# A change to a kernel

A Trainium2 kernel in raw Bass for eight cores. Each change is traced through the code before it is run; then its result is given, and at the end why.

## The inputs

The reference program's inputs, by name, type and shape, before any split over the cores:

~~~text
x: float32 [64, 128, 128]
ctx_1024: float32 [64, 120, 128]
_lenS2: int32 [64]
L0_attn_wq: float32 [128, 128]
L0_attn_wk: float32 [128, 128]
L0_attn_wv: float32 [128, 128]
L0_attn_out_w: float32 [128, 128]
L0_attn_out_b: float32 [128]
L0_xattn_W: float32 [128, 128]
L0_xattn_b: float32 [128]
L0_ffn_router_w: float32 [16, 128]
L0_ffn_bias: float32 [16]
L0_ffn_gate_w: float32 [16, 128, 128]
L0_ffn_up_w: float32 [16, 128, 128]
L0_ffn_down_w: float32 [16, 128, 128]
L0_ffn_sh_gate_w: float32 [128, 256]
L0_ffn_sh_up_w: float32 [128, 256]
L0_ffn_sh_down_w: float32 [256, 128]
~~~

## The kernel

This version passes the check below. Parts that the changes do not touch are left out, as marked.

~~~python
from contextlib import ExitStack
import concourse.bass as bass
from concourse import mybir
F32 = mybir.dt.float32
F32R = mybir.dt.float32r
BF16 = mybir.dt.bfloat16
I32 = mybir.dt.int32
ALU = mybir.AluOpType
ACT = mybir.ActivationFunctionType
AX = mybir.AxisListType
CORES = 8
BATCH, SEQ, DM = 64 // CORES, 128, 128
KEYS = 120
HEADS, HD = 16, 8
NB = 4
W = NB * SEQ
CHUNKS = BATCH // NB
QB = 2
QW = QB * SEQ
QUARTERS = BATCH // QB
QUARTER_UNITS = QB * 4
HU = 4
UB = HEADS // HU
UNITS = BATCH * UB
EXPERTS, GROUPS, PICKED_GROUPS, PICKED = 16, 4, 2, 4
EPG = EXPERTS // GROUPS
SHARED = 2
ALL_E = EXPERTS + SHARED
TILE = 128 // HU
VC = HD + 1
PAIRS = [(0, 0), (0, 1), (1, 0), (1, 1), (0, 2), (2, 0)]
PARTS = 3
MASK_ROWS = SEQ // 2
ROW_GROUPS = len(PAIRS) + 1
BIAS_GROUP = len(PAIRS)
ROWS = MASK_ROWS + ROW_GROUPS * HD
FILLS = 2
EPS = 1e-5
ROUTE_SCALE = 2.5
XSCALE = float(DM) ** -0.5
SENTINEL, TAKEN = -3e38, 3e38
NEG = -1.0e13
EXPERT_ORDER = [EXPERTS, *range(EXPERTS), EXPERTS + 1]
WARM = 15
BUFFERS = 3
BY_CHOICE = 4
FIRST_Q, FIRST_K = 384, 256
THIRDS = 3
PIECES = 3
def steps(table):
    return [(name, int(i)) for name, i in (step.split(".") for step in table.split())]
TENSOR_ORDER = steps("""
# ... lines 53 to 62 left out
VECTOR_ORDER = steps("""
# ... lines 64 to 70 left out
SCALAR_ORDER = steps("""
# ... lines 72 to 79 left out
POOL_ORDER = steps("""
# ... lines 81 to 87 left out
SECOND = [i >= ALL_E and i % 2 for i in range(CHUNKS * ALL_E)]
def count(name, order, step):
    return sum(done == name for done, _ in order[:order.index(step)])
class Signals:
    def __init__(self, nc, ctx):
        def sem(name):
            return ctx.enter_context(nc.semaphore(name))
# ... lines 95 to 108 left out
        self.s_ps, self.mx_ok, self.t_ps = sem("s_ps"), sem("mx_ok"), sem("t_ps")
        self.mt_ps, self.nm_hi, self.nm_ok, self.nm_in = sem("mt_ps"), sem("nm_hi"), sem("nm_ok"), [sem(f"nm_in{g}") for g in range(2)]
        self.p_ok, self.pv_ps = sem("p_ok"), sem("pv_ps")
# ... lines 112 to 119 left out
        self.r_ps, self.r_ok, self.comb_ok = sem("r_ps"), sem("r_ok"), sem("comb_ok")
        self.h_ps, self.u_ps, self.th_ok, self.a_ok = sem("h_ps"), sem("u_ps"), sem("th_ok"), sem("a_ok")
        self.g_ok, self.y_ps, self.ys_ok, self.acc_ok, self.out_ok = sem("g_ok"), sem("y_ps"), sem("ys_ok"), sem("acc_ok"), sem("out_ok")
        self.dve_step, self.len_ok, self.twice_ok, self.eps_ok, self.rs_ok, self.of_head_ok, self.mk_ok, self.last_ok = sem("dve_step"), sem("len_ok"), sem("twice_ok"), sem("eps_ok"), sem("rs_ok"), sem("of_head_ok"), sem("mk_ok"), sem("last_ok")
Q_COLS = ("ident", "wq", "wqs", "cosq", "sinq")
K_COLS = ("wk", "wks", "cosk", "sink", "wv")
LATE_COLS = ("wo", "wx", "rw", "kpos", "qpos", "before_g", "of_high")
WIDTH = {"rw": EXPERTS, "kpos": KEYS, "qpos": 1, "of_high": 1, "before_g": GROUPS * GROUPS}
def columns(tile, names):
    parts, at = [], 0
    for name in names:
        parts.append(tile[:, at:at + WIDTH.get(name, 128)])
        at += WIDTH.get(name, 128)
    return parts
def width(names):
    return sum(WIDTH.get(name, 128) for name in names)
def decoder(nc, x, ctxT, lens, q_side, k_side, late, rows, gate, up, down, mask_rows, bias_rows, out):
# ... lines 137 to 139 left out
    with ctx:
        def sb(name, shape, dt=F32):
            return ctx.enter_context(nc.sbuf_tensor(name, shape, dt))
        def ps(name):
            return ctx.enter_context(nc.psum_tensor(name, [128, W], F32))
# ... lines 145 to 152 left out
        with nc.sbuf_tensor("gate_raw", [DM, ALL_E, 128], F32) as gate_raw, nc.sbuf_tensor("up_raw", [DM, ALL_E, 128], F32) as up_raw:
            pass
        gate_l, up_l = sb("gate_l", [DM, ALL_E, 128], F32R), sb("up_l", [DM, ALL_E, 128], F32R)
        gate_h, up_h = sb("gate_h", [DM, ALL_E, 128], F32R), sb("up_h", [DM, ALL_E, 128], F32R)
        w_d = sb("w_d", [128, ALL_E, DM])
        mhalf, mone = sb("mhalf", [128, QB]), sb("mone", [128, 1])
        xl = sb("xl", [SEQ, BATCH, DM])
        xb = xl
        stats1, mv1 = sb("stats1", [128, 2, QB, 6]), sb("mv1", [128, 2, QB, 2])
        rstd1 = sb("rstd1", [128, 2, QB])
        xn1, xn1T = sb("xn1", [SEQ, NB, DM]), sb("xn1T", [DM, CHUNKS, W])
        rope_b = sb("rope_b", [128, QW])
        qr, kr = sb("qr", [128, W]), sb("kr", [128, W])
        split = sb("split", [128, 2, 2 * PARTS, QW], BF16)
        stack_sb = [sb(f"stacks{c}", [128, HEADS, 2, QW], BF16) for c in range(BUFFERS)]
        stacks = [stack_sb[h % BUFFERS] for h in range(QUARTERS)]
        Qs, Ks = [t[:, :, 0] for t in stacks], [t[:, :, 1] for t in stacks]
        mask_sb = sb("mask_sb", [MASK_ROWS, 2, SEQ], BF16)
        Vs = sb("Vs", [SEQ, CHUNKS, NB, HEADS, VC])
        mx = sb("mx", [128, 2, 2 * HEADS])
        high = sb("high", [2 * HEADS, 2, SEQ], BF16)
        nm = sb("nm", [128, 2, SEQ], BF16)
        of_head = sb("of_head", [128, HEADS], BF16)
        PT = sb("PT", [128, 2, W])
        ctxs = sb("ctxs", [DM, BATCH, KEYS])
        len_i, len_f = sb("len_i", [128, BATCH], I32), sb("len_f", [128, BATCH])
        kmask, qmask = sb("kmask", [128, BATCH, KEYS]), sb("qmask", [128, BATCH])
        VWs = sb("VWs", [KEYS, CHUNKS, W])
        Uc = sb("Uc", [128, W])
        rsum, at, atT = sb("rsum", [128, 2, HEADS]), sb("at", [SEQ, 2, DM]), sb("atT", [DM, 2, SEQ])
        x1, xw = sb("x1", [SEQ, BATCH, DM]), sb("xw", [SEQ, BATCH, DM])
        x2 = xw
        stats, mv, rstd = sb("stats", [128, 2, 6]), sb("mv", [128, 2, 2]), sb("rstd", [128, 2])
        xn2, xn2T = sb("xn2", [SEQ, 2, DM]), sb("xn2T", [DM, 2, SEQ])
        sm, sd, smax = sb("sm", [SEQ, 2, KEYS]), sb("sd", [SEQ, 2, KEYS]), sb("smax", [128, 2])
        P2, P2T = sb("P2", [SEQ, 2, KEYS]), sb("P2T", [KEYS, 2, SEQ])
        sum2, rsum2 = sb("sum2", [128, 2]), sb("rsum2", [128, 2])
        xn3 = x1
        x3T = xn1
        x3h, x3l = sb("x3h", [DM, CHUNKS, W], F32R), sb("x3l", [DM, CHUNKS, W], F32R)
        rth, rex = sb("rth", [128, NB, EXPERTS]), sb("rex", [128, NB, EXPERTS])
        score = sb("score", [128, NB, EXPERTS])
        choice, picked = sb("choice", [128, NB, EXPERTS + PICKED]), sb("picked", [128, NB, EXPERTS + PICKED])
        top = sb("top", [128, NB, 2 * PICKED])
        comb = sb("comb", [128, CHUNKS, NB, EXPERTS])
        top_a, top_b = sb("top_a", [128, NB, GROUPS, 2]), sb("top_b", [128, NB, GROUPS, 2])
        gsum, gsec, glow = (sb(n, [128, NB, GROUPS]) for n in ("gsum", "gsec", "glow"))
        grank, gsel, gfill = (sb(n, [128, NB, GROUPS]) for n in ("grank", "gsel", "gfill"))
        gcmp, geq = sb("gcmp", [128, NB, GROUPS, GROUPS]), sb("geq", [128, NB, GROUPS, GROUPS])
        tsum, trec = sb("tsum", [128, NB]), sb("trec", [128, NB])
        th = sb("th", [128, 2, W])
        gb = xn1T
        act_a = th
        yw = [t[:, :].rearrange("p (b d) -> p b d", b=NB) for t in (qr, kr)]
        pS, pT, pV, pX0, pX1, pH, pU, pY = (ps(n) for n in ("pS", "pT", "pV", "pX0", "pX1", "pH", "pU", "pY"))
        pX = (pX0, pX1)
        R_BANK = (pY,) * (CHUNKS - 1) + (pX[(BATCH - 1) % 2],)
        H_BANK, U_BANK, Y_BANK = (pH, pS), (pU, pT), (pY, pV)
        M_BANK = (pX1, pX1, pX1, pY) + (pV,) * (BATCH - 4)
        def third(i):
            return slice(i % THIRDS * ALL_E // THIRDS, (i % THIRDS + 1) * ALL_E // THIRDS)
        def before(e):
            same = [k for k in range(e) if SECOND[k] == SECOND[e]]
            return same[-1] if same else None
        s = Signals(nc, ctx)
        block = ctx.enter_context(nc.Block())
        STACKED = [16 * (len(PAIRS) + int(h < BUFFERS)) for h in range(QUARTERS)]
        def group_rows(g):
            first = MASK_ROWS + g
            return slice(first, first + ROW_GROUPS * (HD - 1) + 1, ROW_GROUPS)
        def half(h):
            return slice(h % 2 * QW, (h % 2 + 1) * QW)
        def pair(h):
            return slice(h % 2 * QB, (h % 2 + 1) * QB)
        def quarter(h):
            return slice(h * QB, (h + 1) * QB)
        def parts(h, k, p):
            return split[:, h % 2, PARTS + p if k else PARTS - 1 - p, :]
        def max_T(b):
            return M_BANK[b][0:2 * HEADS, 0:SEQ]
        def fill(engine_copy, h, k, part):
            heads = slice(part * HEADS // FILLS, (part + 1) * HEADS // FILLS)
            dst = stacks[h][0:MASK_ROWS, heads, k].rearrange("p h (b t) -> p h b t", b=QB)
            src = mask_sb[:, k, :].unsqueeze(1).unsqueeze(1).broadcast_to([MASK_ROWS, HEADS // FILLS, QB, SEQ])
            engine_copy(dst, src).then_inc(s.filled[h], 1)
        def fill_at(engine_copy, i):
            fill(engine_copy, i // (2 * FILLS), i // FILLS % 2, i % FILLS)
        @block.sync
        def _(sp):
            def bias(h):
                sp.dma_start(stacks[h][group_rows(BIAS_GROUP)], bias_rows).then_inc(s.stack_in[h], 16)
            def stack(h):
                if h >= BUFFERS:
                    sp.wait_ge(s.t_ps, (h - BUFFERS + 1) * QUARTER_UNITS)
                for (q, k), q_ok, k_ok in zip(PAIRS, (s.q0_ok, s.q0_ok, s.q1_ok, s.q1_ok, s.q0_ok, s.q2_ok), (s.k0_ok, s.k1_ok, s.k0_ok, s.k1_ok, s.k2_ok, s.k0_ok)):
                    sp.wait_ge(q_ok, h + 1)
                    sp.wait_ge(k_ok, h + 1)
                    two = split[:, h % 2, PARTS - 1 - q:PARTS + k + 1:k + q + 1, :]
                    sp.dma_start(stacks[h][group_rows(PAIRS.index((q, k)))], two).then_inc(s.stack_in[h], 16)
            def load(h):
                sp.dma_start(xl[:, quarter(h), :], x_c[h]).then_inc(s.x_in[h], 16)
            load(0)
            sp.dma_start(mask_sb[:, :, :], mask_rows).then_inc(s.mask_in, 16)
            load(1)
            sp.dma_start(q_sb[:, FIRST_Q:], q_side[:, FIRST_Q:]).then_inc(s.qb_in, 16)
            sp.dma_start(k_sb[:, FIRST_K:], k_side[:, FIRST_K:]).then_inc(s.kb_in, 16)
            bias(0)
            load(2)
            load(3)
            sp.dma_start(len_i[:, :], lens.unsqueeze(0).broadcast_to([128, BATCH])).then_inc(s.c_in, 16)
            sp.dma_start(ctxs[:, :, :], ctxT.rearrange("b d k -> d b k")).then_inc(s.c_in, 16)
            sp.dma_start(late_sb[:, :], late).then_inc(s.late_in, 16)
            stack(0)
            bias(1)
            sp.dma_start(rows_sb[:, :], rows.unsqueeze(0).broadcast_to([128, rows.shape[0]])).then_inc(s.rows_in, 16)
            stack(1)
            bias(2)
            sp.dma_start(gate_raw[:, :, :], gate).then_inc(s.gate_in, 16)
            stack(2)
            sp.dma_start(up_raw[:, :, :], up).then_inc(s.up_in, 16)
            stack(3)
            sp.dma_start(w_d[:, :, :], down).then_inc(s.down_in, 16)
            sp.wait_ge(s.acc_ok, 2 * ALL_E)
            sp.dma_start(out_c[0], x2[:, 0:NB, :]).then_inc(s.out_ok, 16)
            sp.wait_ge(s.last_ok, 1)
            sp.dma_start(out_c[1][:, 0:QB], x2[:, NB:NB + QB, :]).then_inc(s.out_ok, 16)
            sp.wait_ge(s.out_ok, 16 * (CHUNKS + 1))
        @block.gpsimd
        def _(pool):
# ... lines 282 to 284 left out
            sums = [0]
            def rstd_of(dst, var, signal, added=False):
                if not added:
                    sums[0] += 1
                    pool.tensor_scalar(var, var, EPS, None, ALU.add).then_inc(s.eps_ok, 1)
                    pool.wait_ge(s.eps_ok, sums[0])
                pool.tensor_tensor(dst, var, mhalf[:, 0:var.shape[1]], ALU.pow).then_inc(signal, 1)
            for step, i in POOL_ORDER:
# ... lines 293 to 305 left out
                if step == "XK":
                    pool.wait_ge(s.qa_in, 16)
                    pool.wait_ge(s.cleared, 7)
                    pool.tensor_tensor(of_head[0:2 * HEADS, :], idf[0:2 * HEADS, 0:HEADS], idf[0:2 * HEADS, HEADS:2 * HEADS], ALU.add).then_inc(s.of_head_ok, 1)
                if step == "A3":
                    pool.wait_ge(s.q0_ok, h + 1)
# ... lines 312 to 315 left out
                if step == "XB":
                    if h == 0:
                        pool.wait_ge(s.rows_in, 16)
                    pool.wait_ge(s.xn1_ok, h + 1)
                    pool.tensor_tensor(xb[:, quarter(h)], xl[:, quarter(h)], bo_b.unsqueeze(1).broadcast_to([128, QB, DM]), ALU.add).then_inc(s.xb_ok, 1)
                if step == "MK":
                    if i == 0:
# ... lines 323 to 325 left out
                        pool.wait_ge(s.len_ok, 1)
                        pool.tensor_scalar(qmask[:, :], len_f[:, :], qpos, NEG, ALU.is_le, ALU.mult).then_inc(s.len_ok, 1)
                        pool.wait_ge(s.len_ok, 2)
                    pool.tensor_scalar(kmask[:, i, :], kpos, len_f[:, i:i + 1], qmask[:, i:i + 1], ALU.is_ge, ALU.mult).then_inc(s.mk_ok, 1)
                if step == "M":
                    pool.wait_ge(s.mx_ok, (i + 1) * UB)
                    if i >= 2:
                        pool.wait_ge(s.mt_ps, i - 1)
                    pool.tensor_copy(mx[:, g, HEADS:], mx[:, g, 0:HEADS]).then_inc(s.twice_ok, 1)
                if step == "W":
# ... lines 336 to 339 left out
                    pool.wait_ge(s.high_ok, w + 1)
                    pool.tensor_tensor(lo[:, piece, :], raw[:, piece, :], hi[:, piece, :].bitcast(F32), ALU.subtract).then_inc(s.low_ok, 1)
                if step == "N2":
                    pool.wait_ge(s.var2_ok, i + 1)
                    rstd_of(rstd[:, g:g + 1], mv[:, g, 1:2], s.rstd2_ok)
                if step == "XW":
                    if i == 0:
                        pool.wait_ge(s.rows_in, 16)
                    pool.wait_ge(s.x1_ok, i + 1)
                    pool.tensor_tensor(xw[:, i, :], x1[:, i, :], bx_b, ALU.add).then_inc(s.xw_ok, 1)
                if step == "C6":
                    pool.wait_ge(s.p2_ok, i + 1)
# ... lines 352 to 355 left out
                if step == "F":
# ... lines 357 to 363 left out
                    so_far = x2[:, m * NB + p * QB:m * NB + (p + 1) * QB, :]
                    pool.tensor_tensor(so_far, yw[e % 2][:, p * QB:(p + 1) * QB], so_far, ALU.add).then_inc(s.acc_ok, 1)
        @block.scalar
        def _(act):
            def copy(dst, src, signal):
                act.activation(dst, src, ACT.Copy).then_inc(signal, 1)
            act.dma_start(q_sb[:, 0:FIRST_Q], q_side[:, 0:FIRST_Q]).then_inc(s.qa_in, 16)
            act.dma_start(k_sb[:, 0:FIRST_K], k_side[:, 0:FIRST_K]).then_inc(s.ka_in, 16)
            for step, i in SCALAR_ORDER:
# ... lines 373 to 398 left out
                if step == "VW":
                    act.wait_ge(s.vw_ps, c + 1)
                    copy(VWs[:, c], pX0[0:KEYS, :], s.vw_ok)
                if step == "M":
                    act.wait_ge(s.mt_ps, i + 1)
                    act.activation(high[:, g, :], max_T(i), ACT.Copy, scale=-1.0).then_inc(s.nm_hi, 1)
                if step == "MD":
                    act.wait_ge(s.nm_ok, i + 1)
                    h, seq = i // QB, slice(g * SEQ, (g + 1) * SEQ)
                    first = MASK_ROWS + (HD - 2) * ROW_GROUPS + BIAS_GROUP
                    act.dma_start(Qs[h][first:first + ROW_GROUPS + 1:ROW_GROUPS, :, seq], nm[0:2 * HEADS, g, :]).then_inc(s.nm_in[g], 16)
                if step == "T":
                    act.wait_ge(s.t_ps, i + 1)
                    if i >= 2:
                        act.wait_ge(s.pv_ps, i - 1)
                    act.activation(PT[:, i % 2, :], pT[:, :], ACT.Exp).then_inc(s.p_ok, 1)
                if step == "U":
                    act.wait_ge(s.pv_ps, (i + 1) * UB)
                    if i > 0:
                        act.wait_ge(s.c1_ps, i)
                    copy(Uc[:, :], pV[:, :], s.uc_ok)
                if step == "C2":
                    act.wait_ge(s.c2_ps, i + 1)
                    copy(atT[:, g], pX[g][:, 0:SEQ], s.atT_ok)
                if step == "C4":
                    act.wait_ge(s.c4_ps, i + 1)
                    copy(xn2T[:, g], pX[g][:, 0:SEQ], s.xn2T_ok)
                if step == "P2":
                    act.wait_ge(s.sd_ok, i + 1)
                    act.activation(P2[:, g], sm[:, g], ACT.Exp, bias=smax[:, g:g + 1], scale=-1.0, accum_out=sum2[:, g:g + 1]).then_inc(s.p2_ok, 1)
                if step == "C6":
                    act.wait_ge(s.c6_ps, i + 1)
                    copy(P2T[:, g], pX[g][0:KEYS, 0:SEQ], s.p2T_ok)
                if step == "W":
                    raw_in, raw, hi = ((s.gate_in, gate_raw, gate_h), (s.up_in, up_raw, up_h))[i // THIRDS]
                    if i % THIRDS == 0:
                        act.wait_ge(raw_in, 16)
                    copy(hi[:, third(i), :], raw[:, third(i), :], s.high_ok)
                if step == "L3":
                    bank = R_BANK[c]
                    act.wait_ge(s.x3_ps, c + 1)
                    copy(x3h[:, c], bank[:, :], s.x3T_ok)
                    copy(x3T[:, :, :].rearrange("p b t -> p (b t)"), bank[:, :], s.x3T_ok)
                if step == "R":
                    act.wait_ge(s.r_ps, c + 1)
                    logits = R_BANK[c][:, 0:NB * EXPERTS].rearrange("p (b e) -> p b e", b=NB)
                    act.activation(rth[:, :, :], logits, ACT.Tanh, scale=0.5).then_inc(s.r_ok, 1)
                    act.activation(rex[:, :, :], logits, ACT.Exp, scale=-1.0).then_inc(s.r_ok, 1)
                if step == "E":
                    act.wait_ge(s.h_ps, i + 1)
                    if i >= 2:
                        act.wait_ge(s.g_ok, i - 1)
                    act.activation(th[:, i % 2, :], H_BANK[SECOND[i]][:, :], ACT.Tanh, scale=0.5).then_inc(s.th_ok, 1)
                if step == "F":
                    m, place = divmod(i, ALL_E)
                    e, bank = EXPERT_ORDER[place], Y_BANK[SECOND[i]]
                    act.wait_ge(s.y_ps, i + 1)
                    if i == 0:
                        act.wait_ge(s.q2_ok, QUARTERS)
                        act.wait_ge(s.k2_ok, QUARTERS)
                    if i >= 2:
                        act.wait_ge(s.acc_ok, 2 * (i - 1))
                    if place == 1:
                        act.wait_ge(s.comb_ok, m + 1)
                    if e < EXPERTS:
                        for q in range(NB):
                            last = act.activation(yw[i % 2][:, q, :], bank[:, q * SEQ:(q + 1) * SEQ], ACT.Copy, scale=comb[:, m, q, e:e + 1])
                    else:
                        last = act.activation((qr, kr)[i % 2][:, :], bank[:, :], ACT.Copy)
                    last.then_inc(s.ys_ok, 1)
            act.wait_ge(s.last_ok, 2)
            act.dma_start(out_c[1][:, QB:NB], x2[:, NB + QB:2 * NB, :]).then_inc(s.out_ok, 16)
        @block.vector
        def _(dve):
            steps = [0]
            def link(ins):
                steps[0] += 1
                ins.then_inc(s.dve_step, 1)
                dve.wait_ge(s.dve_step, steps[0])
            def moments(src, st, mean_var, signal, add=False):
                rows_n = src.shape[1]
                for q in range(rows_n):
                    last = dve.bn_stats(st[:, q, :], src[:, q, :])
                link(last)
                for q in range(rows_n):
                    last = dve.bn_aggr(mean_var[:, q, :], st[:, q, :])
                if add:
                    link(last)
                    last = dve.tensor_scalar(mean_var[:, :, 1], mean_var[:, :, 1], EPS, None, ALU.add)
                last.then_inc(signal, 1)
            def normalise(dst, src, mean_var, dev, signal):
                for q in range(src.shape[1]):
                    last = dve.tensor_scalar(dst[:, q, :], src[:, q, :], mean_var[:, q, 0:1], dev[:, q:q + 1], ALU.subtract, ALU.mult)
                last.then_inc(signal, 1)
            def by_batch(tile):
                return tile.unsqueeze(1).broadcast_to([128, QB, SEQ])
            for step, i in VECTOR_ORDER:
                c, g, h = i, i % 2, i
                one = slice(g, g + 1)
                if step == "FL":
                    dve.wait_ge(s.mask_in, 16)
                    fill_at(dve.tensor_copy, i)
                if step == "A0":
                    dve.wait_ge(s.x_in[h], 16)
                    if h >= 2:
                        dve.wait_ge(s.xn1_ok, h - 1)
                    moments(xl[:, quarter(h)], stats1[:, g], mv1[:, g], s.var1_ok, add=h == 0)
                if step == "N1":
                    dve.wait_ge(s.rstd1_ok, h + 1)
# ... lines 508 to 510 left out
                if step in ("AQ", "AK"):
# ... lines 512 to 520 left out
                    for name, done in (("AQ", s.rq_ok), ("AK", s.rk_ok)):
                        if count(name, VECTOR_ORDER, (step, i)):
                            dve.wait_ge(done, count(name, VECTOR_ORDER, (step, i)))
                    link(dve.tensor_tensor(three[1], three[3], by_batch(sin), ALU.mult))
                    dve.tensor_tensor(r[:, half(h)], r[:, half(h)], rope_b[:, :], ALU.add).then_inc((s.rq_ok, s.rk_ok)[k], 1)
                if step == "A3":
                    dve.wait_ge(s.k0_ok, h + 1)
# ... lines 528 to 532 left out
                if step == "S":
                    b, u = divmod(i, UB)
                    dve.wait_ge(s.s_ps, i + 1)
                    if u == 0 and b >= 2:
                        dve.wait_ge(s.mt_ps, b - 1)
                    dve.reduce_max(mx[:, b % 2, u * HU:(u + 1) * HU], pS[:, :].rearrange("p (j k) -> p j k", j=HU), AX.X).then_inc(s.mx_ok, 1)
                if step == "M":
                    dve.wait_ge(s.nm_hi, i + 1)
# ... lines 541 to 544 left out
                    elif i >= 2:
                        dve.wait_ge(s.t_ps, (i - 1) * UB)
                    dve.scalar_tensor_tensor(nm[0:2 * HEADS, g, :], high[:, g, :], of_high, max_T(i), ALU.mult, ALU.subtract).then_inc(s.nm_ok, 1)
                if step == "C1":
                    dve.wait_ge(s.c1_ps, i + 1)
                    heads = pX[g][:, :].rearrange("p (h d) -> p h d", d=TILE)
                    link(dve.reciprocal(rsum[:, g, :], heads[:, :, HD]))
                    dve.tensor_tensor(at[:, g].rearrange("p (h d) -> p h d", d=HD), heads[:, :, 0:HD],
                                      rsum[:, g, :].unsqueeze(2).broadcast_to([128, HEADS, HD]), ALU.mult).then_inc(s.at_ok, 1)
                if step == "C3":
                    dve.wait_ge(s.c3_ps, i + 1)
                    dve.wait_ge(s.xb_ok, i // QB + 1)
                    dve.tensor_tensor(x1[:, i, :], pX[g][:, 0:DM], xb[:, i, :], ALU.add).then_inc(s.x1_ok, 1)
                    if i >= 2:
                        dve.wait_ge(s.xn3_ok, i - 1)
# ... lines 560 to 567 left out
                if step == "C5":
                    dve.wait_ge(s.c5_ps, i + 1)
                    dve.wait_ge(s.mk_ok, i + 1)
                    dve.tensor_tensor_reduce(sm[:, g], pX[g][:, 0:KEYS], kmask[:, i, :], -XSCALE, TAKEN, ALU.add, ALU.min, smax[:, one]).then_inc(s.sd_ok, 1)
                if step == "C7":
                    dve.wait_ge(s.c7_ps, i + 1)
                    dve.wait_ge(s.xw_ok, i + 1)
                    dve.wait_ge(s.rs_ok, i + 1)
                    dve.scalar_tensor_tensor(x2[:, i, :], pX[g][:, 0:DM], rsum2[:, one], xw[:, i, :], ALU.mult, ALU.add).then_inc(s.x2_ok, 1)
                    dve.wait_ge(s.x2_ok, i + 1)
                    moments(x2[:, i:i + 1, :], stats[:, one], mv[:, one], s.var3_ok)
                if step == "L3":
                    dve.wait_ge(s.x3T_ok, 2 * c + 2)
                    dve.tensor_tensor(x3l[:, c], x3T[:, :, :].rearrange("p b t -> p (b t)"), x3h[:, c].bitcast(F32), ALU.subtract).then_inc(s.x3_ok, 1)
                if step[0] == "K":
                    chosen = choice[:, :, 0:EXPERTS]
                if step == "K0":
                    dve.wait_ge(s.r_ok, 2 * c + 2)
                    if c == 0:
                        dve.wait_ge(s.cleared, 5)
                    dve.tensor_scalar(rth[:, :, :], rth[:, :, :], 0.5, 0.5, ALU.mult, ALU.add)
                    link(dve.tensor_scalar(rex[:, :, :], rex[:, :, :], 1.0, None, ALU.add))
                    dve.reciprocal(score[:, :, :], rex[:, :, :])
                    link(dve.tensor_tensor(chosen, rth[:, :, :], rb_b.unsqueeze(1).broadcast_to([128, NB, EXPERTS]), ALU.add))
                if step == "K1":
                    pairs = chosen.rearrange("p b (g t u) -> p b g t u", g=GROUPS, u=2)
# ... lines 594 to 598 left out
                    link(dve.tensor_tensor(gsec[:, :, :], gsec[:, :, :], glow[:, :, :], ALU.max))
                    link(dve.tensor_tensor(gsum[:, :, :], gsum[:, :, :], gsec[:, :, :], ALU.add))
                if step == "K2":
                    shape = [128, NB, GROUPS, GROUPS]
                    mine, other = gsum[:, :, :].unsqueeze(3).broadcast_to(shape), gsum[:, :, :].unsqueeze(2).broadcast_to(shape)
                    earlier = bef_g.rearrange("p (a b) -> p a b", a=GROUPS).unsqueeze(1).broadcast_to(shape)
                    dve.tensor_tensor(gcmp[:, :, :, :], other, mine, ALU.is_gt)
                    link(dve.tensor_tensor(geq[:, :, :, :], other, mine, ALU.is_equal))
                    link(dve.tensor_tensor(geq[:, :, :, :], geq[:, :, :, :], earlier, ALU.mult))
                    link(dve.tensor_tensor(gcmp[:, :, :, :], gcmp[:, :, :, :], geq[:, :, :, :], ALU.add))
                    link(dve.reduce_sum(grank[:, :, :], gcmp[:, :, :, :], AX.X))
                    dve.tensor_scalar(gsel[:, :, :], grank[:, :, :], float(PICKED_GROUPS), None, ALU.is_lt)
                    link(dve.tensor_scalar(gfill[:, :, :], grank[:, :, :], float(PICKED_GROUPS), -1.0, ALU.is_ge, ALU.mult))
                    members = chosen.rearrange("p b (g u) -> p b g u", g=GROUPS)
                    for of_group, op in ((gsel, ALU.mult), (gfill, ALU.add)):
                        link(dve.tensor_tensor(members, members, of_group[:, :, :].unsqueeze(3).broadcast_to([128, NB, GROUPS, EPG]), op))
                if step == "K3":
                    for q in range(NB):
                        last = dve.max(top[:, q, :], choice[:, q, 0:EXPERTS])
                    link(last)
                    link(dve.memset(top[:, :, PICKED:], SENTINEL))
                    for q in range(NB):
                        last = dve.match_replace(picked[:, q, :], top[:, q, :], choice[:, q, :], TAKEN)
                    link(last)
                    link(dve.scalar_tensor_tensor(score[:, :, :], picked[:, :, 0:EXPERTS], TAKEN, score[:, :, :], ALU.is_equal, ALU.mult))
                    link(dve.reduce_sum(tsum[:, :], score[:, :, :], AX.X))
                    link(dve.tensor_scalar(tsum[:, :], tsum[:, :], 1e-20, None, ALU.add))
                    link(dve.reciprocal(trec[:, :], tsum[:, :]))
                    dve.scalar_tensor_tensor(comb[:, c], score[:, :, :], ROUTE_SCALE, trec[:, :].unsqueeze(2).broadcast_to([128, NB, EXPERTS]),
                                             ALU.mult, ALU.mult).then_inc(s.comb_ok, 1)
                if step == "E":
                    dve.wait_ge(s.th_ok, i + 1)
                    dve.scalar_tensor_tensor(act_a[:, i % 2, :], th[:, i % 2, :], 1.0, H_BANK[SECOND[i]][:, :], ALU.add, ALU.mult).then_inc(s.a_ok, 1)
                    dve.wait_ge(s.a_ok, i + 1)
                    dve.wait_ge(s.u_ps, i + 1)
                    if i >= 2:
                        dve.wait_ge(s.y_ps, i - 1)
                    dve.scalar_tensor_tensor(gb[:, i % 2, :], act_a[:, i % 2, :], 0.5, U_BANK[SECOND[i]][:, :], ALU.mult, ALU.mult).then_inc(s.g_ok, 1)
                if step == "F":
                    dve.wait_ge(s.y_ps, i + 1)
                    for p in range(2):
                        dve.wait_ge(s.acc_ok, 2 * (i - 1) + p + 1)
                        half_of = x2[:, i // ALL_E * NB + p * QB:i // ALL_E * NB + (p + 1) * QB, :]
                        y = Y_BANK[SECOND[i]][:, p * QW:(p + 1) * QW].rearrange("p (b d) -> p b d", b=QB)
                        dve.tensor_tensor(half_of, y, half_of, ALU.add).then_inc(s.last_ok, 1)
        @block.tensor
        def _(pe):
            def transpose(dst, src):
                return pe.transpose(dst, src, idf)
            pe.wait_ge(s.cleared, 1)
            def warm(bank, n, cols):
                for _ in range(n):
                    pe.matmul(bank[:, 0:cols].rearrange("p (j k) -> p j k", k=128), ones_r[:, :], ones_r[:, :].unsqueeze(1).broadcast_to([128, cols // 128, 128]),
                              start=True, stop=True)
            warm(pV, WARM, W)
            roped = False
            for nth, (step, i) in enumerate(TENSOR_ORDER):
                if step == "KW":
                    if TENSOR_ORDER.index(("V", 0)) > nth:
                        warm(pV, i, QW)
                    else:
                        if not roped:
                            pe.wait_ge(s.rq_ok, QUARTERS)
                            roped = True
                        warm(pU, i, QW)
                    continue
                c, g = i, i % 2
                b, u = i // UB, i % UB
                seq, h = slice(b % QB * SEQ, (b % QB + 1) * SEQ), i
                if step == "A1":
                    if h == 0:
                        pe.wait_ge(s.qa_in, 16)
                    else:
                        pe.wait_ge(s.xT_ok, h)
                    if h >= 2:
# ... lines 674 to 678 left out
                if step in ("AQ", "AK"):
                    plain, swapped, bank, done = ((w_q, w_qs, pU, s.q_ps), (w_k, w_ks, pY, s.k_ps))[int(step == "AK")]
                    if step == "AQ":
                        pe.wait_ge(s.xT_ok, h + 1)
                    else:
                        pe.wait_ge(s.xT_ok, h + 1)
                        pe.wait_ge(s.ka_in, 16)
                    if h > 0:
                        pe.wait_ge((s.rq_ok, s.rk_ok)[int(step == "AK")], h)
                    pe.matmul(bank[:, 0:QW], plain, xn1T[:, h // 2, half(h)], start=True, stop=True)
                    pe.matmul(bank[:, QW:2 * QW], swapped, xn1T[:, h // 2, half(h)], start=True, stop=True).then_inc(done, 1)
                if step == "AV":
                    pe.wait_ge(s.xT_ok, min(h + 2, QUARTERS))
# ... lines 692 to 695 left out
                    for q in range(QB):
                        last = pe.matmul(pH[:, q * SEQ:(q + 1) * SEQ], xn1T[:, h // 2, h % 2 * QW + q * SEQ:h % 2 * QW + (q + 1) * SEQ], w_v, start=True, stop=True)
                    last.then_inc(s.v_ps, 1)
                if step == "VW":
# ... lines 700 to 707 left out
                if step == "S":
# ... lines 709 to 712 left out
                    if i > 0:
                        pe.wait_ge(s.mx_ok, i)
                    for j in range(HU):
                        h = u * HU + j
# ... lines 717 to 727 left out
                if step == "T":
# ... lines 729 to 734 left out
                    if i > 0:
                        pe.wait_ge(s.p_ok, i)
                    for j in range(HU):
                        h = u * HU + j
# ... lines 739 to 743 left out
                if step == "V":
                    pe.wait_ge(s.p_ok, i + 1)
                    if i % QUARTER_UNITS == 0:
                        pe.wait_ge(s.v_ok, i // QUARTER_UNITS + 1)
# ... lines 748 to 751 left out
                    for j in range(HU):
                        last = pe.matmul(pV[j * TILE:j * TILE + VC, u * SEQ:(u + 1) * SEQ], Vs[:, b // NB, b % NB, u * HU + j, :],
                                         PT[:, i % 2, j * SEQ:(j + 1) * SEQ], start=True, stop=True)
                    last.then_inc(s.pv_ps, 1)
                if step == "C1":
                    pe.wait_ge(s.uc_ok, i + 1)
                    if i == 0:
                        pe.wait_ge(s.vw_ok, CHUNKS)
                    if i == 1:
                        pe.wait_ge(s.nm_ok, 3)
# ... lines 762 to 769 left out
                if step == "C3":
                    pe.wait_ge(s.atT_ok, i + 1)
                    pe.matmul(pX[g][:, 0:DM], atT[:, g], w_o, start=True, stop=True).then_inc(s.c3_ps, 1)
                if step == "C4":
                    pe.wait_ge(s.xn2_ok, i + 1)
                    transpose(pX[g][:, 0:SEQ], xn2[:, g]).then_inc(s.c4_ps, 1)
                if step == "C5":
                    pe.wait_ge(s.xn2T_ok, i + 1)
                    pe.matmul(pX[g][:, 0:KEYS], xn2T[:, g], ctxs[:, i, :], start=True, stop=True).then_inc(s.c5_ps, 1)
                if step == "C6":
                    pe.wait_ge(s.p2_ok, i + 1)
                    transpose(pX[g][0:KEYS, 0:SEQ], P2[:, g]).then_inc(s.c6_ps, 1)
                if step == "C7":
                    pe.wait_ge(s.p2T_ok, i + 1)
                    pe.matmul(pX[g][:, 0:DM], P2T[:, g], VWs[:, i // NB, i % NB * DM:(i % NB + 1) * DM], start=True, stop=True).then_inc(s.c7_ps, 1)
                if step in ("L3", "R"):
                    bank = R_BANK[c]
                if step == "L3":
                    pe.wait_ge(s.xn3_ok, (c + 1) * NB)
                    if c == 0:
                        pe.wait_ge(s.nm_ok, 4)
                        pe.wait_ge(s.xT_ok, QUARTERS)
                    for q in range(NB):
                        last = transpose(bank[:, q * SEQ:(q + 1) * SEQ], xn3[:, c * NB + q, :])
                    last.then_inc(s.x3_ps, 1)
                if step == "R":
                    pe.wait_ge(s.x3T_ok, 2 * c + 2)
                    for q in range(NB):
                        last = pe.matmul(bank[:, q * EXPERTS:(q + 1) * EXPERTS], x3T[:, q, :], w_r, start=True, stop=True)
                    last.then_inc(s.r_ps, 1)
                if step in ("E", "F"):
                    m, place = divmod(i, ALL_E)
                    e, past = EXPERT_ORDER[place], before(i)
                if step == "E":
                    if i == 0:
                        pe.wait_ge(s.low_ok, 2 * THIRDS * PIECES)
                        pe.wait_ge(s.v_ok, QUARTERS)
                        pe.wait_ge(s.rq_ok, QUARTERS)
                        pe.wait_ge(s.rk_ok, QUARTERS)
                    if place == 0:
                        pe.wait_ge(s.x3_ok, m + 1)
                    for banks, hi, lo, free, done, over in ((H_BANK, gate_h, gate_l, s.a_ok, s.h_ps, s.mx_ok), (U_BANK, up_h, up_l, s.g_ok, s.u_ps, s.p_ok)):
                        bank = banks[SECOND[i]][:, :]
                        if past is not None:
                            pe.wait_ge(free, past + 1)
                        elif SECOND[i]:
                            pe.wait_ge(over, UNITS)
                        pe.matmul(bank, lo[:, e, :], x3h[:, m], start=True, stop=False)
                        pe.matmul(bank, hi[:, e, :], x3l[:, m], start=False, stop=False)
                        pe.matmul(bank, hi[:, e, :], x3h[:, m], start=False, stop=True).then_inc(done, 1)
                if step == "F":
                    if i == 0:
                        pe.wait_ge(s.down_in, 16)
                        pe.wait_ge(s.r_ok, 2)
                    pe.wait_ge(s.g_ok, i + 1)
                    if past is not None:
                        pe.wait_ge(s.ys_ok, past + 1)
                    elif SECOND[i]:
                        pe.wait_ge(s.uc_ok, BATCH)
                    for q in range(NB):
                        last = pe.matmul(Y_BANK[SECOND[i]][:, q * SEQ:(q + 1) * SEQ], gb[:, i % 2, q * SEQ:(q + 1) * SEQ], w_d[:, e, :], start=True, stop=True)
                    last.then_inc(s.y_ps, 1)
BY_DIM = [h * HD + d for d in range(HD) for h in range(HEADS)]
def constants():
    import numpy as np
    bf = mybir.dt.np(BF16)
    f = np.float32
    pos = np.arange(SEQ, dtype=f)
    half = DM // 2
    freqs = (f(1.0) / np.power(f(10000.0), np.arange(half, dtype=f) / f(half), dtype=f)).astype(f)
    ang = (pos[:, None] * freqs[None, :]).astype(f)
    cos, sin = np.cos(ang).T, np.sin(ang).T
    cos, sin = np.concatenate([cos, cos])[BY_DIM], np.concatenate([-sin, sin])[BY_DIM]
    scale = f(1.0 / np.sqrt(HD))
    slopes = np.array([2.0 ** (-8.0 * (i + 1) / HEADS) for i in range(HEADS)], f)
    def parts(a):
        got = []
        for _ in range(PARTS):
            got.append(a.astype(bf))
            a = a - got[-1].astype(f)
        return np.stack(got)
    bias = parts(np.tile(slopes[:, None] * pos[None, :], (1, QB)))
    ones = np.ones_like(bias)
    half_bias = np.stack([np.concatenate([ones, -bias, np.zeros_like(bias[:2])]), np.concatenate([bias, ones, ones[:2]])], 2)
    first = 2 * np.arange(SEQ // 2, dtype=f)[:, None]
    mask_q = np.where(pos == first, f(2.0 ** 40), np.where(pos == first + 1, f(2.0 ** -43), f(0.0)))
    mask_k = np.where(pos == first, f(-2.0 ** -83), np.where(pos == first + 1, f(-1.0), np.where(pos > first, f(-2.0 ** 83), f(0.0))))
    ident = np.eye(128, dtype=f)
    return {
        "cosq": (cos * scale).astype(f), "sinq": (sin * scale).astype(f), "cosk": cos.astype(f), "sink": sin.astype(f),
        "ident": ident,
        "mask_rows": np.stack([mask_q, mask_k], 1).astype(bf), "bias_rows": half_bias,
        "kpos": np.tile(np.arange(KEYS, dtype=f), (128, 1)), "qpos": pos[:, None].copy(),
        "of_high": np.repeat(np.array([0.0, -1.0, 0.0, 0.0], f), [HEADS, HEADS, HEADS, DM - 3 * HEADS])[:, None],
        "before_g": np.tile(np.tril(np.ones((GROUPS, GROUPS), f), -1).reshape(1, -1), (128, 1)),
    }
def kernel(**inputs):
# ... lines 867 to 871 left out
    def swapped(w):
        return np.concatenate([w[half:], w[:half]])[BY_DIM].T
    def by_row(routed, shared):
        return np.concatenate([routed.transpose(1, 0, 2), shared], 1)
    def split_shared(w):
        return w.reshape(DM, SHARED, DM)
    cols = constants()
    cols |= {
        "wq": a["L0_attn_wq"][BY_DIM].T, "wqs": swapped(a["L0_attn_wq"]), "wk": a["L0_attn_wk"][BY_DIM].T, "wks": swapped(a["L0_attn_wk"]),
        "wv": a["L0_attn_wv"].T, "wo": a["L0_attn_out_w"].T, "wx": a["L0_xattn_W"].T, "rw": a["L0_ffn_router_w"].T,
    }
    whole = {
        "q_side": np.concatenate([cols[n] for n in Q_COLS], 1), "k_side": np.concatenate([cols[n] for n in K_COLS], 1),
        "late": np.concatenate([cols[n] for n in LATE_COLS], 1),
        "rows": np.concatenate([a["L0_attn_out_b"], a["L0_xattn_b"], a["L0_ffn_bias"]]),
        "gate": by_row(a["L0_ffn_gate_w"], split_shared(a["L0_ffn_sh_gate_w"])), "up": by_row(a["L0_ffn_up_w"], split_shared(a["L0_ffn_sh_up_w"])),
# ... lines 888 to 894 left out
        for core in range(CORES)
    ]
    nc = bacc.Bacc("TRN2", target_bir_lowering=False, num_devices=1)
    args = [nc.dram_tensor(k, v.shape, mybir.dt.from_np(v.dtype), kind="ExternalInput").ap() for k, v in per_core[0].items()]
    args.append(nc.dram_tensor("out_dram", (BATCH, SEQ, DM), F32, kind="ExternalOutput").ap())
# ... lines 900 to 903 left out
~~~

## The check

Each version is built for the chip and then run in the instruction-level simulator with its race detector on. The run must end, and the outputs must be finite and agree with the reference within bounds. A version can fail by a data race, a semaphore race, a deadlock, NaN or inf, wrong values, a read of memory that it has not written, or a refusal by the build. The simulator fills memory that was never written with NaN and refuses most reads of bytes that still belong to an earlier tile.

## Change 1, to the kernel above

~~~diff
--- before.py
+++ after.py
@@ -211,6 +211,10 @@
         M_BANK = (pX1, pX1, pX1, pY) + (pV,) * (BATCH - 4)
         def third(i):
             return slice(i % THIRDS * ALL_E // THIRDS, (i % THIRDS + 1) * ALL_E // THIRDS)
+        def columns_of(i):
+            if i < CHUNKS * ALL_E - 1:
+                return [(i + 1, slice(0, W), H_BANK[SECOND[i]], U_BANK[SECOND[i]], Y_BANK[SECOND[i]])]
+            return [(i + 1, slice(0, QW), pS, pT, pV), (i + 2, slice(QW, W), pX0, pX1, pS)]
         def before(e):
             same = [k for k in range(e) if SECOND[k] == SECOND[e]]
             return same[-1] if same else None
@@ -445,10 +449,11 @@
                     act.activation(rth[:, :, :], logits, ACT.Tanh, scale=0.5).then_inc(s.r_ok, 1)
                     act.activation(rex[:, :, :], logits, ACT.Exp, scale=-1.0).then_inc(s.r_ok, 1)
                 if step == "E":
-                    act.wait_ge(s.h_ps, i + 1)
                     if i >= 2:
                         act.wait_ge(s.g_ok, i - 1)
-                    act.activation(th[:, i % 2, :], H_BANK[SECOND[i]][:, :], ACT.Tanh, scale=0.5).then_inc(s.th_ok, 1)
+                    for nth, cols, h_bank, u_bank, y_bank in columns_of(i):
+                        act.wait_ge(s.h_ps, nth)
+                        act.activation(th[:, i % 2, cols], h_bank[:, cols], ACT.Tanh, scale=0.5).then_inc(s.th_ok, 1)
                 if step == "F":
                     m, place = divmod(i, ALL_E)
                     e, bank = EXPERT_ORDER[place], Y_BANK[SECOND[i]]
@@ -627,19 +632,20 @@
                     dve.scalar_tensor_tensor(comb[:, c], score[:, :, :], ROUTE_SCALE, trec[:, :].unsqueeze(2).broadcast_to([128, NB, EXPERTS]),
                                              ALU.mult, ALU.mult).then_inc(s.comb_ok, 1)
                 if step == "E":
-                    dve.wait_ge(s.th_ok, i + 1)
-                    dve.scalar_tensor_tensor(act_a[:, i % 2, :], th[:, i % 2, :], 1.0, H_BANK[SECOND[i]][:, :], ALU.add, ALU.mult).then_inc(s.a_ok, 1)
-                    dve.wait_ge(s.a_ok, i + 1)
-                    dve.wait_ge(s.u_ps, i + 1)
-                    if i >= 2:
-                        dve.wait_ge(s.y_ps, i - 1)
-                    dve.scalar_tensor_tensor(gb[:, i % 2, :], act_a[:, i % 2, :], 0.5, U_BANK[SECOND[i]][:, :], ALU.mult, ALU.mult).then_inc(s.g_ok, 1)
+                    for nth, cols, h_bank, u_bank, y_bank in columns_of(i):
+                        dve.wait_ge(s.th_ok, nth)
+                        dve.scalar_tensor_tensor(act_a[:, i % 2, cols], th[:, i % 2, cols], 1.0, h_bank[:, cols], ALU.add, ALU.mult).then_inc(s.a_ok, 1)
+                        dve.wait_ge(s.a_ok, nth)
+                        dve.wait_ge(s.u_ps, nth)
+                        if i >= 2:
+                            dve.wait_ge(s.y_ps, i - 1)
+                        dve.scalar_tensor_tensor(gb[:, i % 2, cols], act_a[:, i % 2, cols], 0.5, u_bank[:, cols], ALU.mult, ALU.mult).then_inc(s.g_ok, 1)
                 if step == "F":
-                    dve.wait_ge(s.y_ps, i + 1)
                     for p in range(2):
+                        dve.wait_ge(s.y_ps, i + 1 + p)
                         dve.wait_ge(s.acc_ok, 2 * (i - 1) + p + 1)
                         half_of = x2[:, i // ALL_E * NB + p * QB:i // ALL_E * NB + (p + 1) * QB, :]
-                        y = Y_BANK[SECOND[i]][:, p * QW:(p + 1) * QW].rearrange("p (b d) -> p b d", b=QB)
+                        y = columns_of(i)[p][4][:, p * QW:(p + 1) * QW].rearrange("p (b d) -> p b d", b=QB)
                         dve.tensor_tensor(half_of, y, half_of, ALU.add).then_inc(s.last_ok, 1)
         @block.tensor
         def _(pe):
@@ -808,27 +814,30 @@
                         pe.wait_ge(s.rk_ok, QUARTERS)
                     if place == 0:
                         pe.wait_ge(s.x3_ok, m + 1)
-                    for banks, hi, lo, free, done, over in ((H_BANK, gate_h, gate_l, s.a_ok, s.h_ps, s.mx_ok), (U_BANK, up_h, up_l, s.g_ok, s.u_ps, s.p_ok)):
-                        bank = banks[SECOND[i]][:, :]
-                        if past is not None:
-                            pe.wait_ge(free, past + 1)
-                        elif SECOND[i]:
-                            pe.wait_ge(over, UNITS)
-                        pe.matmul(bank, lo[:, e, :], x3h[:, m], start=True, stop=False)
-                        pe.matmul(bank, hi[:, e, :], x3l[:, m], start=False, stop=False)
-                        pe.matmul(bank, hi[:, e, :], x3h[:, m], start=False, stop=True).then_inc(done, 1)
+                    for nth, cols, h_bank, u_bank, y_bank in columns_of(i):
+                        if nth > CHUNKS * ALL_E:
+                            pe.wait_ge(s.r_ok, 2 * CHUNKS)
+                        for bank, hi, lo, free, done, over in ((h_bank[:, cols], gate_h, gate_l, s.a_ok, s.h_ps, s.mx_ok), (u_bank[:, cols], up_h, up_l, s.g_ok, s.u_ps, s.p_ok)):
+                            if past is not None:
+                                pe.wait_ge(free, past + 1)
+                            elif SECOND[i]:
+                                pe.wait_ge(over, UNITS)
+                            pe.matmul(bank, lo[:, e, :], x3h[:, m, cols], start=True, stop=False)
+                            pe.matmul(bank, hi[:, e, :], x3l[:, m, cols], start=False, stop=False)
+                            pe.matmul(bank, hi[:, e, :], x3h[:, m, cols], start=False, stop=True).then_inc(done, 1)
                 if step == "F":
                     if i == 0:
                         pe.wait_ge(s.down_in, 16)
                         pe.wait_ge(s.r_ok, 2)
-                    pe.wait_ge(s.g_ok, i + 1)
                     if past is not None:
                         pe.wait_ge(s.ys_ok, past + 1)
                     elif SECOND[i]:
                         pe.wait_ge(s.uc_ok, BATCH)
-                    for q in range(NB):
-                        last = pe.matmul(Y_BANK[SECOND[i]][:, q * SEQ:(q + 1) * SEQ], gb[:, i % 2, q * SEQ:(q + 1) * SEQ], w_d[:, e, :], start=True, stop=True)
-                    last.then_inc(s.y_ps, 1)
+                    for nth, cols, h_bank, u_bank, y_bank in columns_of(i):
+                        pe.wait_ge(s.g_ok, nth)
+                        for q in range(cols.start // SEQ, cols.stop // SEQ):
+                            last = pe.matmul(y_bank[:, q * SEQ:(q + 1) * SEQ], gb[:, i % 2, q * SEQ:(q + 1) * SEQ], w_d[:, e, :], start=True, stop=True)
+                        last.then_inc(s.y_ps, 1)
 BY_DIM = [h * HD + d for d in range(HD) for h in range(HEADS)]
 def constants():
     import numpy as np
~~~

### Trace

1. Hunks in order.
 - `columns_of(i)`: new helper. It gives one tuple `(i+1, 0:512, H, U, Y)` for i < 35. At i = 35 it gives `(36, 0:256, pS, pT, pV)` and `(37, 256:512, pX0, pX1, pS)`.
 - ACT "E": Tanh per tuple into `th[:, i%2, cols]`; waits `h_ps >= nth`, after the `g_ok` wait instead of before it.
 - DVE "E": both scalar_tensor_tensor per tuple; touches th_ok, a_ok, u_ps, y_ps, g_ok.
 - DVE "F": waits `y_ps >= i+1+p` per half; takes the bank from `columns_of(i)[p][4]`.
 - PE "E": six matmuls per tuple, with a new wait `r_ok >= 2 * CHUNKS` when nth > 36.
 - PE "F": `g_ok >= nth` inside the loop, and one `y_ps` increment per tuple.

2. Ordinary trips. CHUNKS * ALL_E = 36, so i = 0 gives nth 1, slice(0, 512), pH, pU, pY. At i = 19, SECOND is true, giving nth 20, pS, pT, pV. These equal the old counts, banks and full widths: `x3h[:, m, cols]` is [128, 512], and `range(0, 4)` covers the four q. On ACT, `g_ok >= i-1` now stands before `h_ps`. PE's E(i) never waits on that Tanh, so swapping two waits of one queue alters nothing. On PE F, `ys_ok` now precedes `g_ok`, with both still ahead of the matmuls.

3. Names. PE's outer loop is `for nth, (step, i) in enumerate(TENSOR_ORDER)`, and the new inner loops rebind `nth`. Does KW then see a wrong index? `TENSOR_ORDER.index(("V", 0)) > nth` runs at the top of a trip, after enumerate has set nth again. `cols` in `warm` is a parameter. Neither leaks.

4. PE E at i = 35. `before(35)` = 33. The first tuple waits `a_ok >= 34` and writes pS[:, 0:256], then waits `g_ok >= 34` and writes pT[:, 0:256]; h_ps and u_ps become 36. The old code used the same frees. The second tuple waits `r_ok >= 4`, then writes pX0[:, 256:512] and pX1[:, 256:512]; the counters become 37. Each three-matmul group opens with `start=True` and closes before the next. The four groups lie in four banks, so no first_mm clears bits of an open group. Outputs are 256 fp32, half a bank, and the moving slices are 256 columns of F32R: legal in shape.

5. Are pX0 and pX1 free? `R_BANK` is `(pY, pX[7 % 2])` = (pY, pX1), so pX1's last users are L3.1 and R.1. ACT reads the logits in two activations, each adding one to r_ok, so 4 means both chunks' pairs are complete. L3.1's ACT copies came before R.1 through `x3T_ok >= 2*c + 2`. For pX0, the last printed user is C7 at i = 6, read by DVE for x2. PE's L3.1 waits `xn3_ok >= 8`, and xn3 of sequence 6 comes from x2 of 6. E.18 waits `x3_ok >= 2`, so that chain is behind PE before E.35. The bank rule of the Trainium skill's PSUM page, that two engines must not touch one bank and quadrant together even at different columns, is therefore met here by semaphores rather than by the column split. The lines that increment xn3_ok are left out; its meaning as normalised x2 follows from L3 transposing `xn3`.

6. Can `r_ok >= 4` deadlock, with R.1 later than E.35 on PE? The order table is left out, so the old waits must answer. E.35 already waits `g_ok >= 34`. DVE E.33 waits `y_ps >= 32`, which is PE F.31, which waits `ys_ok >= 30`. ACT F.19 has `place == 1` and waits `comb_ok >= 2`, and K3 of chunk 1 needs r_ok 4. So r_ok is already 4 whenever the old waits pass. The new wait cannot block anything that formerly ran.

7. ACT and DVE E at i = 35.
 - ACT waits `g_ok >= 34` once, so th slot 1 is free of trip 33. It takes h_ps 36, reads pS[:, 0:256] and raises th_ok to 36; then h_ps 37, pX0[:, 256:512], th_ok 37.
 - DVE waits th_ok 36, reads pS into act_a[:, 1, 0:256] in place over th, and raises a_ok to 36. It waits a_ok 36 and u_ps 36, then y_ps 34, and writes gb[:, 1, 0:256]: g_ok 36. The second tuple repeats this with 37, pX0 and pX1.
 - ACT's second Tanh can run beside DVE's first operation: th columns 256:512 against 0:256, and pX0 against pS and pT. No byte or bank is shared. ACT and DVE reads of pX0 are ordered by th_ok 37.
 - Each DVE instruction takes one PSUM input, the other input being SBUF. The a_ok wait covers the same-engine read after write for each half.

8. PE F at i = 35. `ys_ok >= 34` frees pV of F.33. nth 36: `g_ok >= 36`, q = 0, 1 into pV[:, 0:256], y_ps 36. nth 37: `g_ok >= 37`, q = 2, 3 into pS[:, 256:512], y_ps 37. Does that overwrite or collide with H's first half, in the same bank pS? ACT's read raised th_ok 36, which DVE awaited; DVE's read raised a_ok 36, which DVE awaited before g_ok 36 and so before 37. Both readers are finished. The start flag clears bits of a completed group only. PE reads gb columns 0:256 while DVE may write 256:512, which are disjoint.

9. DVE F. The index `[p]` with p = 1 needs a two-entry list, so i must be 35. VECTOR_ORDER is left out, but `last_ok` is awaited at 1 and 2 and followed by the stores of the last chunk, so F there stands for the final expert. p = 0: y_ps 36, acc_ok 69, reads pV[:, 0:256]. p = 1: y_ps 37, acc_ok 70, reads pS[:, 256:512]. Thirty-five Pool folds of two increments give 70. While DVE reads pV, PE may write pS, a different bank.

10. Counters. Each of h_ps, u_ps, th_ok, a_ok, g_ok and y_ps keeps one incrementing engine and ends at 37. ACT F.34 waits y_ps 35, which F.34 alone reaches in PE order; a first tuple of F.35 comes later on that queue. `past + 1` is at most 34, below the doubled step. No count is shifted for an earlier trip.

11. Progress of the last step: PE E.35 waits for nothing of E.35 on ACT or DVE; ACT needs PE and DVE's E.33; DVE needs ACT, PE and F.33; PE F.35 needs DVE. No cycle appears. Values: each column receives the same three products and the same down projection as before, so the sums do not change.

12. Weighing. No printed line leads to a fault. The riskiest new access is the write of pS[:, 256:512] in F.35, closed by `pe.wait_ge(s.g_ok, nth)` at 37; next is pX1 in E.35, closed by `r_ok >= 2 * CHUNKS`. Left-out order tables and xn3 lines leave a small remainder. The forecast is that the version will pass.

Verdict before the run: it passes the check (chance of passing: 92 in 100).

### Result

The version passed the check.

## Why change 1 passed

A near version failed with a data race:

~~~text
PsumBankConflict: PSUM bank conflict (core 0): Activation READ(pS) and the earlier PE WRITE(pS) both use PSUM bank 0, partitions 0-31, and nothing orders them: the earlier instruction is PE instruction #1021 and engine Activation is only synchronized with PE instructions through #1015.
Prior Instruction I-3398 :  PE Matmult out=[dt.float32@pS_set+256:[[512, 128], [1, 256]]] in=[dt.float32r@x3h_set+768:[[1024, 128], [1, 256]], dt.float32r@gate_h_set+2176:[[2304, 128], [1, 128]]] start_tensor_calc=False stop_tensor_calc=True tile_size=(128, 128) tile_position=(0, 0)  update:S[h_ps]++1
[cut]
~~~

From that version to this one (the hunks that bear on the fault; 3 others are left out):

~~~diff
--- before.py
+++ after.py
@@ -213,6 +213,7 @@
             return slice(i % THIRDS * ALL_E // THIRDS, (i % THIRDS + 1) * ALL_E // THIRDS)
         def columns_of(i):
-            n = 2 if i == CHUNKS * ALL_E - 1 else 1
-            return [(i + 1 + p, slice(p * W // n, (p + 1) * W // n)) for p in range(n)]
+            if i < CHUNKS * ALL_E - 1:
+                return [(i + 1, slice(0, W), H_BANK[SECOND[i]], U_BANK[SECOND[i]], Y_BANK[SECOND[i]])]
+            return [(i + 1, slice(0, QW), pS, pT, pV), (i + 2, slice(QW, W), pX0, pX1, pS)]
         def before(e):
             same = [k for k in range(e) if SECOND[k] == SECOND[e]]
@@ -451,7 +452,7 @@
                     if i >= 2:
                         act.wait_ge(s.g_ok, i - 1)
-                    for nth, cols in columns_of(i):
+                    for nth, cols, h_bank, u_bank, y_bank in columns_of(i):
                         act.wait_ge(s.h_ps, nth)
-                        act.activation(th[:, i % 2, cols], H_BANK[SECOND[i]][:, cols], ACT.Tanh, scale=0.5).then_inc(s.th_ok, 1)
+                        act.activation(th[:, i % 2, cols], h_bank[:, cols], ACT.Tanh, scale=0.5).then_inc(s.th_ok, 1)
                 if step == "F":
                     m, place = divmod(i, ALL_E)
@@ -814,7 +815,8 @@
                     if place == 0:
                         pe.wait_ge(s.x3_ok, m + 1)
-                    for nth, cols in columns_of(i):
-                        for banks, hi, lo, free, done, over in ((H_BANK, gate_h, gate_l, s.a_ok, s.h_ps, s.mx_ok), (U_BANK, up_h, up_l, s.g_ok, s.u_ps, s.p_ok)):
-                            bank = banks[SECOND[i]][:, cols]
+                    for nth, cols, h_bank, u_bank, y_bank in columns_of(i):
+                        if nth > CHUNKS * ALL_E:
+                            pe.wait_ge(s.r_ok, 2 * CHUNKS)
+                        for bank, hi, lo, free, done, over in ((h_bank[:, cols], gate_h, gate_l, s.a_ok, s.h_ps, s.mx_ok), (u_bank[:, cols], up_h, up_l, s.g_ok, s.u_ps, s.p_ok)):
                             if past is not None:
                                 pe.wait_ge(free, past + 1)
~~~

The place that could most easily have broken is `E` for i = 35. `columns_of(35)` splits it into two halves, and PE issues the second without waiting for ACT or DVE to finish the first.

The near version kept both halves in the same banks, `H_BANK[SECOND[i]][:, cols]` on ACT and `banks[SECOND[i]][:, cols]` on PE. ACT waits `h_ps` 36 and reads columns 0:256 of pS while PE writes columns 256:512. The message shows this pair: a PE Matmult into `pS_set+256`, reading `x3h_set+768`, with `update:S[h_ps]++1`, against an Activation READ of pS.

The rule that decides it is in the message and in the Trainium skill's PSUM page: two engines on one bank and quadrant need an order even at disjoint columns.

The passing version returns `(i + 1, slice(0, QW), pS, pT, pV), (i + 2, slice(QW, W), pX0, pX1, pS)`, so the second half's gate and up matmuls use pX0 and pX1. `pe.wait_ge(s.r_ok, 2 * CHUNKS)` places them after ACT's reads of the last logits in pX1, an order that by step 6 the older waits already gave. pS is written again only in `F`, after `g_ok` 37, when both first-half readers are done.

In the base kernel one full-width group per bank, awaited by `h_ps`, avoided the overlap.

The trace in hindsight. Steps 5, 7 and 8 decided it: the second half's gate and up matmuls lie in other banks, those banks' former readers are finished, and pS is reused only after `g_ok` 37. Recounts agree: `before(35)` is 33, the new pairs take the split counters to 37, and 35 folds of two give `acc_ok` 70. Step 5 rested partly on the left-out `xn3_ok` increments, and step 9 on the left-out `VECTOR_ORDER`, for taking DVE `F` to be i = 35. The simulator's pass settles both doubts for the check; no chip run is shown.

To carry over. When one PSUM tile's work is split into column halves so that engines overlap, check that a half being written and a half being read lie in different banks, and that each borrowed bank's earlier readers are awaited.
